# A change to a kernel

A Trainium2 kernel in raw Bass. Each change is traced through the code before it is run; then its result is given, and at the end why.

## The kernel

This version passes the check below. Parts that the changes do not touch are left out, as marked.

~~~python
from contextlib import ExitStack
import concourse.bass as bass
from concourse import mybir
P = 128
ALU = mybir.AluOpType
ACT = mybir.ActivationFunctionType
AX_X = mybir.AxisListType.X
F32 = mybir.dt.float32
F32R = mybir.dt.float32r
F16 = mybir.dt.float16
BF16 = mybir.dt.bfloat16
I32 = mybir.dt.int32
def build_xattn_moe(nc, x, ctx_in, wq, bq, wk, bk, wv, bv, wg, bg, w1, b1, w2, b2, out):
    NB, S, D = x.shape
    NE, _, F = w1.shape
    HEADS = 16
    HD = D // HEADS
    DC = D // P
    FC = F // P
    HC = HEADS // DC
    GH = 4
    NG = HEADS // GH
    VW = 32
    U = 4
    NU = NB // U
    N = NB * S
    TPE = N // P
    ITEM = 2 * P
    ROW = D + NE
    SKIP = 2 * N
    SCALE = 1.0 / HD ** 0.5
    TOPK = 2
    assert S == P and NU >= 2 and NE == 8
    x_v = x.rearrange("b s d -> s b d")
    out_v = out
    out_rows = out.rearrange("b s d -> (b s) d")
    w1_v = w1.rearrange("e (c p) f -> e p c f", p=P)
    w2_v = w2.rearrange("e (c p) d -> e p c d", p=P)
    table = nc.dram_tensor("token_table", [N, ROW], F32).ap()
    table_v = table.rearrange("(b s) d -> b s d", s=S)
    with ExitStack() as stack:
        def sb(name, shape, dt=F32):
            return stack.enter_context(nc.sbuf_tensor(name, shape, dt))
        def sem(name):
            return stack.enter_context(nc.semaphore(name))
        ident = sb("ident", [P, P])
        head_mask = sb("head_mask", [P, HC])
        earlier = sb("earlier", [P, P], BF16)
        ones_bf = sb("ones_bf", [P, P], BF16)
        iota_s = sb("iota_s", [P, P], F16)
        iota_c = sb("iota_c", [P, P], F16)
        codes = sb("codes", [P, U, NE])
        iota_i = sb("iota_i", [P, P], I32)
        codes_i = sb("codes_i", [P, U, NE], I32)
        tok_i = sb("tok_i", [P, NB], I32)
        tok1 = sb("tok1", [P, NB])
        minus_half = sb("minus_half", [P, NB])
        wq_sb = sb("wq_sb", [P, DC, D])
        wk_sb = sb("wk_sb", [P, DC, D])
        wv_sb = sb("wv_sb", [P, DC, D])
        wg_sb = sb("wg_sb", [P, DC, NE])
        bv_bc = sb("bv_bc", [P, D])
        bg_bc = sb("bg_bc", [P, NE])
        b2_bc = sb("b2_bc", [P, NE, D])
        NBR = NE * FC + 2 * DC
        bias_rows = sb("bias_rows", [NBR, P])
        bias_cols = sb("bias_cols", [P, NBR])
        x_all = sb("x_all", [P, NB, D])
        ctx_sb = sb("ctx_sb", [P, D])
        stats = sb("stats", [P, NB, 6])
        mv = sb("mv", [P, NB, 2])
        mean = sb("mean", [P, NB])
        rstd = sb("rstd", [P, NB])
        vare = sb("vare", [P, NB])
        xn = sb("xn", [P, D])
        xcT = sb("xcT", [P, 2 * DC, P])
        qkT = sb("qkT", [P, 2 * DC, P])
        kmask = sb("kmask", [P, DC, HC, P])
        v_ext = sb("v_ext", [P, HEADS, VW])
        negmax = sb("negmax", [P, HEADS])
        probs = sb("probs", [P, HEADS, P])
        pT = sb("pT", [P, 2, GH, P])
        oT_sb = sb("oT_sb", [P, NG, P])
        inv_sum = sb("inv_sum", [P, HEADS])
        att = sb("att", [P, D])
        x1 = sb("x1", [P, D])
        stats2 = sb("stats2", [P, 6])
        mv2 = sb("mv2", [P, 2])
        vare2 = sb("vare2", [P, 1])
        rstd2 = sb("rstd2", [P, 1])
        xn2 = sb("xn2", [P, D])
        xn2T = sb("xn2T", [P, DC, P])
        lg = sb("lg", [P, U, NE])
        lgs = sb("lgs", [P, U, NE])
        ex = sb("ex", [P, U, NE])
        lgm = sb("lgm", [P, U, NE])
        eq = sb("eq", [P, U, NE])
        biggest = sb("biggest", [P, TOPK, U])
        ex_sum = sb("ex_sum", [P, U])
        den = sb("den", [P, U])
        inv_den = sb("inv_den", [P, U])
        top = sb("top", [P, TOPK, U])
# ... lines 103 to 113 left out
        rank = sb("rank", [P, TOPK, U])
        rank_i = sb("rank_i", [P, TOPK, U], I32)
        tile_i = sb("tile_i", [P, TOPK, U], I32)
        slot_i = sb("slot_i", [P, TOPK, U], I32)
        slot_f = sb("slot_f", [P, TOPK, U])
        col_f = sb("col_f", [P, TOPK, U])
        hot_s = sb("hot_s", [P, TOPK * U, P], F16)
        hot_c = sb("hot_c", [P, TOPK * U, P], F16)
        ids = sb("ids", [P, NE * TPE])
        ids_f = sb("ids_f", [P, NE * TPE])
        ids_get = sb("ids_get", [P, NE * TPE], I32)
        ids_put = sb("ids_put", [P, NE * TPE], I32)
        cnt_f = sb("cnt_f", [P, NE])
        cnt_i = sb("cnt_i", [P, NE], I32)
        items = sb("items", [P, NE], I32)
        more_items = sb("more_items", [P, NE], I32)
        w1_raw = [sb(f"w1_raw{i}", [P, DC, F]) for i in range(2)]
        w2_raw = [sb(f"w2_raw{i}", [P, FC, D]) for i in range(2)]
        w1_hi = [sb(f"w1_hi{i}", [P, DC, F], F32R) for i in range(2)]
        w2_hi = [sb(f"w2_hi{i}", [P, FC, D], F32R) for i in range(2)]
        w1_lo = [sb(f"w1_lo{i}", [P, DC, F], F32R) for i in range(2)]
        w2_lo = [sb(f"w2_lo{i}", [P, FC, D], F32R) for i in range(2)]
        get_idx = sb("get_idx", [P, 2], I32)
        put_new = sb("put_new", [P, 2], I32)
        put_next = sb("put_next", [P, 2], I32)
        put_idx = sb("put_idx", [P, 2], I32)
        rows0 = sb("rows0", [P, ROW])
        rows1 = sb("rows1", [P, ROW])
        rows = [rows0, rows1]
        cw_next = sb("cw_next", [P, 2, NE])
        cw_now = sb("cw_now", [P, 2, NE])
        xT_hi = sb("xT_hi", [P, DC, ITEM], F32R)
        xT_lo = sb("xT_lo", [P, DC, ITEM], F32R)
        gelu_table = sb("gelu_table", [P, 1])
        bias_now = [sb(f"bias_now{i}", [P, FC]) for i in range(2)]
        h_chunk = sb("h_chunk", [P, 4, ITEM])
        hT_hi = sb("hT_hi", [P, FC, ITEM], F32R)
        hT_lo = sb("hT_lo", [P, FC, ITEM], F32R)
        yb = sb("yb", [P, 2, D])
        yw0 = sb("yw0", [P, D])
        yw1 = sb("yw1", [P, D])
        yw = [yw0, yw1]
        ps = stack.enter_context(nc.psum_tensor("ps", [P, 8, 512], F32))
        PT, OB, MB = 4, 6, 7
        RK = D
        x_in = [sem("x_in_first"), sem("x_in_rest")]
        ctx_s = sem("ctx_loaded")
        wts_in = sem("attn_weights_loaded")
        small_in = sem("bias_rows_loaded")
        bcast_in = sem("broadcast_biases_loaded")
        b2_in = sem("b2_loaded")
        consts = sem("constants_built")
        pool_step = sem("pool_step")
        bias_ps = sem("biases_transposed")
        dve_step = sem("dve_step")
        stats_done = sem("ln1_stats_done")
        rstd_done = sem("ln1_rstd_done")
        xn_done = sem("xn_done")
        xcT_ps = sem("xcT_in_psum")
        xcT_sb = sem("xcT_in_sbuf")
        qk_ps = sem("qk_in_psum")
        qk_sb = sem("qk_in_sbuf")
        v_ps = sem("v_in_psum")
        v_sb = sem("v_in_sbuf")
        kmask_s = sem("kmask_done")
        s_ps = sem("scores_in_psum")
        max_s = sem("negmax_done")
        exp_s = sem("probs_done")
        pT_ps = sem("pT_in_psum")
        pT_dve = sem("pT_copied_by_dve")
        pT_act = sem("pT_copied_by_act")
        pv_s = sem("pv_in_psum")
        o_sb = sem("oT_in_sbuf")
        o_ps = sem("o_in_psum")
        x1_s = sem("x1_done")
        x1_out = sem("x1_stored")
        var2_s = sem("ln2_var_done")
        rstd2_s = sem("ln2_rstd_done")
        xn2_s = sem("xn2_done")
        xn2_out = sem("xn2_stored")
# ... lines 194 to 215 left out
        h_ps = sem("hidden_in_psum")
        h_act = sem("hidden_gelu_done")
        hi_done = sem("weights_high_parts_done")
        lo1_done = sem("w1_low_part_done")
        lo2_done = sem("w2_low_part_done")
        bias_s = sem("expert_bias_copied")
        xt_hi = sem("item_high_part_done")
        h_hi = sem("hidden_high_parts_done")
        h_sb = sem("hidden_pairs_split")
        y_ps = sem("y_in_psum")
        y_b = sem("y_biased")
        y_s = sem("y_scaled")
        cw_moved = sem("cw_moved")
        put_s = sem("rows_added")
        put_q = sem("put_queue_moved")
        block = stack.enter_context(nc.Block())
        wait_registers = {}
        def wait_alone(eng, signal, value):
            if not isinstance(value, int):
                if eng.engine not in wait_registers:
                    wait_registers[eng.engine] = eng.alloc_register(f"wait_value_{len(wait_registers)}")
                eng.reg_mov(wait_registers[eng.engine], value)
                value = wait_registers[eng.engine]
            eng.wait_ge(consts, 1)
            eng.wait_ge(signal, value)
        def groups(eng, body):
            body(0, False)
            with eng.Fori(1, NU - 1) as q:
                body(q, False)
            body(NU - 1, True)
        @block.sync
        def _(sp):
            sp.dma_start(x_all[:, 0:U, :], x_v[:, 0:U, :]).then_inc(x_in[0], 16)
            sp.dma_start(ctx_sb[:], ctx_in[0]).then_inc(ctx_s, 16)
            sp.dma_start(x_all[:, U:, :], x_v[:, U:, :]).then_inc(x_in[1], 16)
            for b in range(2):
                sp.wait_ge(xcT_ps, b + 1)
                sp.dma_start(ctx_sb[:], ctx_in[b + 1]).then_inc(ctx_s, 16)
            def store_cw(q):
                sp.wait_ge(cw_s, q + 1)
                sp.dma_start(table_v[bass.ds(q * U, U), :, D:ROW].rearrange("b s e -> s b e"),
                             cw[:]).then_inc(cw_out, 16)
            def body(q, last):
                for u in range(U):
                    b = q * U + u
                    sp.wait_ge(x1_s, b + 1)
                    sp.dma_start(out_v[bass.ds(b, 1)].rearrange("o s d -> (o s) d"), x1[:]).then_inc(x1_out, 16)
                    sp.wait_ge(xn2_s, b + 1)
                    sp.dma_start(table_v[bass.ds(b, 1), :, 0:D].rearrange("o s d -> (o s) d"),
                                 xn2[:]).then_inc(xn2_out, 16)
                    if not (last and u >= U - 3):
                        sp.wait_ge(xcT_ps, b + 3)
                        sp.dma_start(ctx_sb[:], ctx_in[bass.ds(b + 3, 1)].rearrange("o s d -> (o s) d")
                                     ).then_inc(ctx_s, 16)
                    if u == 3 and not (isinstance(q, int) and q == 0):
                        store_cw(q - 1)
            groups(sp, body)
            store_cw(NU - 1)
            sp.wait_ge(x1_out, NB * 16)
            sp.wait_ge(xn2_out, NB * 16)
            sp.wait_ge(cw_out, (NU + 1) * 16)
            sp.wait_ge(gat, 32)
            with sp.Fori(0, NE // 2 - 1) as pair:
                for par in range(2):
                    sp.wait_ge(lo1_done, pair * 2 + (par + 1))
                    sp.wait_ge(lo2_done, pair * 2 + (par + 1))
                    e = pair * 2 + (par + 2)
                    sp.dma_start(w1_raw[par][:], w1_v[bass.ds(e, 1)].rearrange("o p c f -> (o p) c f")
                                 ).then_inc(w_in[par], 16)
                    sp.dma_start(w2_raw[par][:], w2_v[bass.ds(e, 1)].rearrange("o p c d -> (o p) c d")
                                 ).then_inc(w_in[par], 16)
            sp.wait_ge(lists, 1)
            done = sp.alloc_register("sp_items_done")
            sp.reg_mov(done, 0)
            for e in range(NE):
                n = sp.value_load(items[0:1, e:e + 1], min_val=2, max_val=N // ITEM)
                sp.reg_add(done, done, n)
            total = sp.snap(done)
            wait_alone(sp, put_s, (total + 3) * 32)
        @block.tensor
        def _(pe):
            def rank_group(q):
                pe.wait_ge(pick_s, q + 1)
                rk = ps[:, MB, RK:RK + U * NE]
                pk = picked[:].rearrange("p u e -> p (u e)")
                pe.matmul(rk, earlier[:], pk, start=True, stop=False)
                for d in range(1, U):
                    pe.matmul(rk[:, d * NE:], ones_bf[:], pk[:, :(U - d) * NE], start=False, stop=False)
                for u in range(U):
                    m = pe.matmul(rk[:, u * NE:(u + 1) * NE], ones_bf[:], run[:], start=False, stop=(u == U - 1))
                m.then_inc(rank_ps, 1)
            def place_ids(q):
                pe.wait_ge(hot_s_done, q + 1)
                for k in range(TOPK * U):
                    m = pe.matmul(ps[:, MB, 384:512], hot_s[:, k, :], hot_c[:, k, :],
                                  start=(k == 0), stop=(k == TOPK * U - 1))
                m.then_inc(ids_ps, 1)
            def turn_inputs(b):
                pe.wait_ge(consts, 1)
                pe.wait_ge(xn_done, b + 1)
                pe.wait_ge(ctx_s, (b + 1) * 16)
                if isinstance(b, int) and b == 0:
                    pass
                else:
                    pe.wait_ge(v_sb, b)
                for j in range(2 * DC):
                    src = xn if j < DC else ctx_sb
                    m = pe.transpose(ps[:, MB, j * P:(j + 1) * P], src[:, (j % DC) * P:(j % DC + 1) * P], ident[:])
                m.then_inc(xcT_ps, 1)
            def project_qk(b):
                pe.wait_ge(xcT_sb, b + 1)
                if isinstance(b, int) and b == 0:
                    pe.wait_ge(wts_in, 64)
                for j in range(2 * DC):
                    w = wq_sb if j < DC else wk_sb
                    src = 0 if j < DC else DC
                    for c in range(DC):
                        m = pe.matmul(ps[:, OB, j * P:(j + 1) * P], w[:, c, (j % DC) * P:(j % DC + 1) * P],
                                      xcT[:, src + c, :], start=(c == 0), stop=(c == DC - 1))
                m.then_inc(qk_ps, 1)
            def project_v(b):
                for c in range(DC):
                    m = pe.matmul(ps[:, MB, 0:D], xcT[:, DC + c, :], wv_sb[:, c, :],
                                  start=(c == 0), stop=(c == DC - 1))
                m.then_inc(v_ps, 1)
            def scores(b, chunks=range(DC)):
                pe.wait_ge(qk_sb, b + 1)
                for c in chunks:
                    pe.wait_ge(kmask_s, b * DC + c + 1)
                    for g in range(HC // GH):
                        m = pe.matmul(ps[:, c * (HC // GH) + g, :], qkT[:, c, :],
                                      kmask[:, c, g * GH:(g + 1) * GH, :], start=True, stop=True)
                    m.then_inc(s_ps, 1)
            def turn_probs(b, g):
                pe.wait_ge(exp_s, b * NG + g + 1)
                if g >= 2:
                    pe.wait_ge(pT_act if g % 2 else pT_dve, b * (NG // 2) + g // 2)
                elif g == 1 and not (isinstance(b, int) and b == 0):
                    pe.wait_ge(lg_read, b)
                for i in range(GH):
                    m = pe.transpose(ps[:, PT + g % 2, i * P:(i + 1) * P], probs[:, g * GH + i, :], ident[:])
                m.then_inc(pT_ps, 1)
            def times_v(b, g, more1):
                pe.wait_ge(pT_act if g % 2 else pT_dve, b * (NG // 2) + g // 2 + 1)
                if g == 0:
                    pe.wait_ge(v_sb, b + 1)
                    if more1:
                        pe.wait_ge(qk_sb, b + 2)
                for i in range(GH):
                    m = pe.matmul(ps[i * VW:(i + 1) * VW, OB, g * P:(g + 1) * P],
                                  v_ext[:, g * GH + i, :], pT[:, g % 2, i, :], start=True, stop=True,
                                  tile_position=(0, i * VW))
                m.then_inc(pv_s, 1)
            def body(q, last):
                for u in range(U):
                    b = q * U + u
                    more1 = not (last and u >= U - 1)
                    more2 = not (last and u >= U - 2)
                    turn_probs(b, 0)
                    turn_probs(b, 1)
                    for g in range(NG):
                        times_v(b, g, more1)
                        if g + 2 < NG:
                            turn_probs(b, g + 2)
                    if more1:
                        scores(b + 1, [0])
                    if more2:
                        if u == 2 and not (isinstance(q, int) and q == 0):
                            pe.wait_ge(rank_read, q)
                        if u == 0 and not (isinstance(q, int) and q == 0):
                            pe.wait_ge(ids_s, q)
                        turn_inputs(b + 2)
                    pe.wait_ge(o_sb, b + 1)
                    for g in range(NG):
                        m = pe.transpose(ps[:, PT, g * P:(g + 1) * P], oT_sb[:, g, :], ident[:])
                    m.then_inc(o_ps, 1)
                    if more1:
                        scores(b + 1, range(1, DC))
                    if more2:
                        project_qk(b + 2)
                    pe.wait_ge(xn2_s, b + 1)
                    for c in range(DC):
                        m = pe.transpose(ps[:, PT + 1, c * P:(c + 1) * P], xn2[:, c * P:(c + 1) * P], ident[:])
                    m.then_inc(xn2T_ps, 1)
                    if more2:
                        project_v(b + 2)
                    pe.wait_ge(xn2T_sb, b + 1)
                    for c in range(DC):
                        m = pe.matmul(ps[:, PT + 1, D + u * NE:D + (u + 1) * NE], xn2T[:, c, :], wg_sb[:, c, :],
                                      start=(c == 0), stop=(c == DC - 1))
                    m.then_inc(lg_ps, 1)
                    if u == 1 and not (isinstance(q, int) and q == 0):
                        rank_group(q - 1)
                    if u == 3 and not (isinstance(q, int) and q == 0):
                        place_ids(q - 1)
            pe.wait_ge(consts, 1)
            pe.wait_ge(small_in, 48)
            pe.transpose(ps[:, PT, 0:NBR], bias_rows[:], ident[0:NBR, 0:NBR]).then_inc(bias_ps, 1)
            turn_inputs(0)
            project_qk(0)
            project_v(0)
            turn_inputs(1)
            scores(0)
            project_qk(1)
            project_v(1)
            groups(pe, body)
            rank_group(NU - 1)
            pe.wait_ge(ids_s, NU)
            place_ids(NU - 1)
            pe.wait_ge(run_s, 1)
            pe.matmul(ps[:, PT + 1, 0:NE], ones_bf[:], picks[:], start=True, stop=True).then_inc(cnt_ps, 1)
            g = pe.alloc_register("pe_item")
            pe.reg_mov(g, 1)
            chunks = pe.alloc_register("pe_chunks")
            pe.reg_mov(chunks, 0)
            pairs = pe.alloc_register("pe_pairs")
            pe.reg_mov(pairs, 0)
            def turn_item(k):
                pe.wait_ge(gat, k * 32)
                pe.wait_ge(xt_sb, k)
                for half in range(2):
                    for c in range(DC):
                        m = pe.transpose(ps[:, OB, c * ITEM + half * P:c * ITEM + (half + 1) * P],
                                         rows[half][:, c * P:(c + 1) * P], ident[:])
                m.then_inc(xt_ps, 1)
            pe.wait_ge(lists, 1)
            turn_item(1)
            with pe.Fori(0, NE // 2) as pair:
                for par in range(2):
                    n = pe.value_load(items[0:1, bass.ds(pair * 2 + par, 1)], min_val=2, max_val=N // ITEM)
                    wait_alone(pe, lo1_done, pair * 2 + (par + 1))
                    with pe.Fori(0, n) as _i:
                        k = pe.snap(g)
                        hc = pe.snap(chunks)
                        hp = pe.snap(pairs)
# ... lines 451 to 457 left out
                                hidden = ps[:, f % 4, 0:ITEM]
                                pe.matmul(hidden, w_hi, xT_lo[:, c, :], start=(c == 0), stop=False)
                                pe.matmul(hidden, w_lo, xT_hi[:, c, :], start=False, stop=False)
                                m = pe.matmul(hidden, w_hi, xT_hi[:, c, :], start=False, stop=(c == DC - 1))
                            m.then_inc(h_ps, 1)
                        turn_item(k + 1)
                        pe.wait_ge(lo2_done, pair * 2 + (par + 1))
                        pe.wait_ge(y_s, k + 1)
                        for f in range(FC):
                            if f % 2 == 0:
                                pe.wait_ge(h_sb, hp + f // 2 + 3)
                            for half in range(2):
                                y = ps[:, PT + half, 0:D]
                                h_lo_f = hT_lo[:, f, half * P:(half + 1) * P]
                                h_hi_f = hT_hi[:, f, half * P:(half + 1) * P]
                                pe.matmul(y, h_lo_f, w2_hi[par][:, f, :], start=(f == 0), stop=False)
                                pe.matmul(y, h_hi_f, w2_lo[par][:, f, :], start=False, stop=False)
                                m = pe.matmul(y, h_hi_f, w2_hi[par][:, f, :], start=False, stop=(f == FC - 1))
                        m.then_inc(y_ps, 1)
                        pe.reg_add(g, g, 1)
                        pe.reg_add(chunks, chunks, FC)
                        pe.reg_add(pairs, pairs, FC // 2)
        @block.scalar
        def _(act):
            act.dma_start(bias_rows[0:NE * FC, :], b1.rearrange("e (f p) -> (e f) p", p=P)).then_inc(small_in, 16)
            act.dma_start(bias_rows[NE * FC:NE * FC + DC, :], bq.rearrange("(c p) -> c p", p=P)).then_inc(small_in, 16)
            act.dma_start(bias_rows[NE * FC + DC:NBR, :], bk.rearrange("(c p) -> c p", p=P)).then_inc(small_in, 16)
            act.dma_start(wq_sb[:], wq.rearrange("(c p) n -> p c n", p=P)).then_inc(wts_in, 16)
            act.dma_start(wk_sb[:], wk.rearrange("(c p) n -> p c n", p=P)).then_inc(wts_in, 16)
            act.dma_start(wv_sb[:], wv.rearrange("(c p) n -> p c n", p=P)).then_inc(wts_in, 16)
            act.dma_start(wg_sb[:], wg.rearrange("(c p) n -> p c n", p=P)).then_inc(wts_in, 16)
            act.dma_start(bv_bc[:], bv.partition_broadcast(P)).then_inc(bcast_in, 16)
            act.dma_start(bg_bc[:], bg.partition_broadcast(P)).then_inc(bcast_in, 16)
            act.dma_start(b2_bc[:], b2.partition_broadcast(P)).then_inc(b2_in, 16)
            for par in range(2):
                act.dma_start(w1_raw[par][:], w1_v[par]).then_inc(w_in[par], 16)
                act.dma_start(w2_raw[par][:], w2_v[par]).then_inc(w_in[par], 16)
            def copy_xcT(b):
                act.wait_ge(xcT_ps, b + 1)
                act.copy(xcT[:], ps[:, MB, :].rearrange("p (j n) -> p j n", j=2 * DC)).then_inc(xcT_sb, 1)
            def round_weights(par, loads):
                act.wait_ge(w_in[par], loads)
                act.copy(w1_hi[par][:], w1_raw[par][:])
                act.copy(w2_hi[par][:], w2_raw[par][:]).then_inc(hi_done, 1)
            def router_exp(q):
                act.wait_ge(lg_s, q + 1)
                act.activation(ex[:], lgs[:], ACT.Exp).then_inc(ex_s, 1)
            def exp_probs(b):
                for g in range(NG):
                    act.wait_ge(max_s, b * NG + g + 1)
                    for h in range(g * GH, (g + 1) * GH):
                        m = act.activation(probs[:, h, :], ps[:, g, (h % GH) * P:(h % GH + 1) * P], ACT.Exp,
                                           bias=negmax[:, h:h + 1])
                    m.then_inc(exp_s, 1)
            def body(q, last):
                for u in range(U):
                    b = q * U + u
                    for g in (1, 3):
                        act.wait_ge(pT_ps, b * NG + g + 1)
                        if g == 3:
                            act.wait_ge(pv_s, b * NG + 2)
                        act.copy(pT[:, 1, :, :], ps[:, PT + 1, :].rearrange("p (i n) -> p i n", i=GH)
                                 ).then_inc(pT_act, 1)
                    act.wait_ge(pv_s, (b + 1) * NG)
                    act.copy(oT_sb[:], ps[:, OB, :].rearrange("p (g n) -> p g n", g=NG)).then_inc(o_sb, 1)
                    if not (last and u >= U - 2):
                        copy_xcT(b + 2)
                    if not (last and u >= U - 1):
                        exp_probs(b + 1)
                    if u == 0 and not (isinstance(q, int) and q == 0):
                        router_exp(q - 1)
                    if last and u == U - 2:
                        round_weights(0, 32)
            copy_xcT(0)
            copy_xcT(1)
            exp_probs(0)
            groups(act, body)
            router_exp(NU - 1)
            g = act.alloc_register("act_chunks")
            act.reg_mov(g, 0)
            def gelu_item(par):
                k = act.snap(g)
                for f in range(FC):
                    act.wait_ge(h_ps, k + f + 1)
                    if f % 2 == 0:
                        act.wait_ge(h_sb, act.snap(p) + f // 2 + 1)
                    act.activation(h_chunk[:, f % 4, :], ps[:, f % 4, 0:ITEM], ACT.Gelu_apprx_tanh,
                                   bias=bias_now[par][:, f:f + 1]).then_inc(h_act, 1)
                act.reg_add(g, g, FC)
                act.reg_add(p, p, FC // 2)
            def expert(e, pair, par, last):
                n = act.value_load(more_items[0:1, bass.ds(e, 1)], min_val=1, max_val=N // ITEM - 1)
                act.wait_ge(bias_s, e + 1)
                gelu_item(par)
                if not last:
                    round_weights(1 - par, (pair + par + 1) * 32)
                with act.Fori(0, n) as _i:
                    gelu_item(par)
            p = act.alloc_register("act_pairs")
            act.reg_mov(p, 0)
            act.activation(gelu_table[:], head_mask[:, 0:1], ACT.Gelu_apprx_tanh)
            act.wait_ge(lists, 1)
            with act.Fori(0, NE // 2 - 1) as pair:
                for par in range(2):
                    expert(pair * 2 + par, pair, par, False)
            for par in range(2):
                expert(NE - 2 + par, NE // 2 - 1, par, par == 1)
        @block.vector
        def _(dve):
            ROUTE_STEPS = 31
            PER_GROUP = 4 * U + ROUTE_STEPS
            step = [0]
            base = [0]
            def did(m):
                step[0] += 1
                m.then_inc(dve_step, 1)
            def settle(own=False):
                if own:
                    wait_alone(dve, dve_step, base[0] + step[0])
                else:
                    dve.wait_ge(dve_step, base[0] + step[0])
            def ln1_stats(first, end):
                for b in range(first, end):
                    did(dve.bn_stats(stats[:, b, :], x_all[:, b, :]))
                settle()
                for b in range(first, end):
                    did(dve.bn_aggr(mv[:, b, :], stats[:, b, :]))
                settle()
                did(dve.tensor_copy(mean[:, first:end], mv[:, first:end, 0:1].rearrange("p b o -> p (b o)")))
                dve.tensor_scalar(vare[:, first:end], mv[:, first:end, 1:2].rearrange("p b o -> p (b o)"),
                                  1e-5, None, ALU.add).then_inc(stats_done, 1)
            def normalise(b):
                dve.wait_ge(rstd_done, 1 if isinstance(b, int) and b < U else 2)
                if isinstance(b, int) and b == 0:
                    pass
                else:
                    dve.wait_ge(xcT_ps, b)
                dve.tensor_scalar(xn[:], x_all[:, bass.ds(b, 1), :].rearrange("p o d -> p (o d)"),
                                  mean[:, bass.ds(b, 1)], rstd[:, bass.ds(b, 1)],
                                  ALU.subtract, ALU.mult).then_inc(xn_done, 1)
            def copy_qk(b):
                dve.wait_ge(qk_ps, b + 1)
                if not (isinstance(b, int) and b == 0):
                    dve.wait_ge(s_ps, b * DC)
                    dve.wait_ge(kmask_s, b * DC)
                dve.tensor_tensor(qkT[:], ps[:, OB, :].rearrange("p (j n) -> p j n", j=2 * DC),
                                  bias_cols[:, NE * FC:NBR].unsqueeze(2).to_broadcast([P, 2 * DC, P]),
                                  ALU.add).then_inc(qk_sb, 1)
            def copy_v(b):
                dve.wait_ge(v_ps, b + 1)
                if not (isinstance(b, int) and b == 0):
                    dve.wait_ge(pv_s, b * NG)
                dve.tensor_tensor(v_ext[:, :, 0:HD], ps[:, MB, 0:D].rearrange("p (h n) -> p h n", h=HEADS),
                                  bv_bc[:].rearrange("p (h n) -> p h n", h=HEADS), ALU.add).then_inc(v_sb, 1)
            def row_max(b, g, n=1):
                dve.wait_ge(s_ps, b * DC + g * DC // NG + 1)
                if g == 0 and not (isinstance(b, int) and b == 0):
                    dve.wait_ge(exp_s, b * NG)
                dve.tensor_reduce(negmax[:, g * GH:(g + n) * GH],
                                  ps[:, g:g + n, :].rearrange("p g (h n) -> p (g h) n", h=GH),
                                  AX_X, ALU.max, negate=True).then_inc(max_s, n)
            def body(q, last):
                step[0] = 0
                base[0] = first_steps + (0 if isinstance(q, int) and q == 0 else q * PER_GROUP - ROUTE_STEPS)
                for u in range(U):
                    b = q * U + u
# ... lines 624 to 648 left out
                    if not (isinstance(q, int) and q == 0 and u == 0):
                        dve.wait_ge(x1_out, b * 16)
                    dve.tensor_tensor(x1[:], att[:], x_all[:, bass.ds(b, 1), :].rearrange("p o d -> p (o d)"),
                                      ALU.add).then_inc(x1_s, 1)
                    dve.wait_ge(x1_s, b + 1)
# ... lines 654 to 678 left out
            def bc(ap):
                return ap.unsqueeze(2).to_broadcast([P, U, NE])
            def experts(ap):
                return ap.rearrange("p k u -> p (k u)").unsqueeze(2).to_broadcast([P, TOPK * U, NE])
            def flat(ap):
                return ap.rearrange("p k u e -> p (k u) e")
            def route(q, u, place):
                if u == 0:
# ... lines 687 to 690 left out
                    elif place == 2:
                        route_mask()
                    else:
                        second_equals()
                elif u == 1:
# ... lines 696 to 699 left out
                    elif place == 2:
                        route_terms(q)
                    else:
                        route_sums()
                elif u == 2:
# ... lines 705 to 708 left out
                    elif place == 2:
                        route_weights(q)
                        route_places()
                    else:
                        route_split()
                else:
                    k, first = place // 2, place % 2 * (U // 2)
                    if place == 0:
# ... lines 717 to 720 left out
            def route_shift(q):
                dve.wait_ge(lg_read, (q + 1) * U)
                largest(0, lg)
                dve.tensor_tensor(lgs[:], lg[:], bc(biggest[:, 0, :]), ALU.subtract).then_inc(lg_s, 1)
                did(dve.tensor_tensor(eq[:], lg[:], bc(biggest[:, 0, :]), ALU.is_equal))
            def route_mask():
                did(dve.scalar_tensor_tensor(lgm[:], onehot[:, 0], -1e30, lg[:], ALU.mult, ALU.add))
                settle()
                largest(1, lgm)
            def second_equals():
                did(dve.tensor_tensor(eq[:], lgm[:], bc(biggest[:, 1, :]), ALU.is_equal))
            def route_pick(q):
                dve.wait_ge(rank_ps, q + 1)
                did(dve.tensor_copy(run[:], picks[:]))
                did(dve.tensor_tensor(picked[:], onehot[:, 0], onehot[:, 1], ALU.add))
                settle()
                did(dve.tensor_tensor(pick_sums[:, 0], picked[:, 0], picked[:, 1], ALU.add))
                dve.tensor_tensor(pick_sums[:, 1], picked[:, 2], picked[:, 3], ALU.add).then_inc(pick_s, 1)
                dve.wait_ge(pick_s, q + 1)
            def route_terms(q):
                dve.wait_ge(ex_s, q + 1)
                did(dve.tensor_reduce(ex_sum[:], ex[:], AX_X, ALU.add))
                for k in range(TOPK):
                    did(dve.tensor_tensor(oht[:, k], onehot[:, k], ex[:], ALU.mult))
                settle()
            def route_sums():
                did(dve.tensor_reduce(top[:], oht[:], AX_X, ALU.add))
                did(dve.tensor_tensor(pick_sums[:, 0], pick_sums[:, 0], pick_sums[:, 1], ALU.add))
                settle()
                did(dve.tensor_tensor(picks[:], run[:], pick_sums[:, 0], ALU.add))
                did(dve.tensor_tensor(den[:], top[:, 0, :], top[:, 1, :], ALU.add))
                settle()
            def route_inverse():
                did(dve.scalar_tensor_tensor(den[:], ex_sum[:], 1e-8, den[:], ALU.mult, ALU.add))
                settle()
                did(dve.reciprocal(inv_den[:], den[:]))
                settle()
            def route_ranks(q):
                dve.wait_ge(rank_ps, q + 2)
                rk = ps[:, MB, RK:RK + U * NE].rearrange("p (u e) -> p u e", u=U)
                for k in range(TOPK):
                    m = dve.tensor_tensor(ohr[:, k], onehot[:, k], rk, ALU.mult)
                m.then_inc(rank_read, 1)
                dve.wait_ge(rank_read, q + 1)
            def route_weights(q):
                did(dve.tensor_tensor(wtop[:], top[:], inv_den[:].unsqueeze(1).to_broadcast([P, TOPK, U]), ALU.mult))
                settle()
                did(dve.tensor_tensor(flat(ohw[:]), flat(onehot[:]), experts(wtop[:]), ALU.mult))
                settle()
                dve.wait_ge(cw_out, (q + 1) * 16)
                dve.tensor_tensor(cw[:], ohw[:, 0], ohw[:, 1], ALU.add).then_inc(cw_s, 1)
            def route_places():
                did(dve.tensor_reduce(rank[:], ohr[:], AX_X, ALU.add))
                settle()
                did(dve.tensor_copy(rank_i[:], rank[:]))
                settle()
            def route_split():
                did(dve.tensor_scalar(tile_i[:], rank_i[:], 7, None, ALU.arith_shift_right))
                did(dve.tensor_scalar(slot_i[:], rank_i[:], P - 1, None, ALU.bitwise_and))
                settle()
            def route_columns():
                did(dve.tensor_copy(slot_f[:], slot_i[:]))
                did(dve.scalar_tensor_tensor(col_f[:], code[:], -float(TPE), tile_i[:], ALU.mult, ALU.add))
                settle()
            def largest(k, values):
                did(dve.tensor_reduce(biggest[:, k, :], values[:], AX_X, ALU.max))
                settle()
            def first_of_equals(k):
                settle()
                did(dve.tensor_tensor(eq[:], eq[:], codes[:], ALU.mult))
                settle()
                did(dve.tensor_reduce(code[:, k, :], eq[:], AX_X, ALU.max))
                settle()
                did(dve.tensor_tensor(onehot[:, k], codes[:], bc(code[:, k, :]), ALU.is_equal))
                settle()
            def one_hots(q, k, first, end):
                for u in range(first, end):
                    dve.tensor_scalar(hot_s[:, k * U + u, :], iota_s[:], slot_f[:, k, u:u + 1], None, ALU.is_equal)
                    m = dve.tensor_scalar(hot_c[:, k * U + u, :], iota_c[:], col_f[:, k, u:u + 1],
                                          tok1[:, bass.ds(q * U + u, 1)], ALU.is_equal, ALU.mult)
                return m
            def route_add(q):
                dve.wait_ge(ids_ps, q + 1)
                dve.wait_ge(ids_s, q + 1)
                dve.tensor_tensor(ids[:], ids[:], ps[:, MB, 384:512], ALU.add).then_inc(ids_s, 1)
# ... lines 806 to 813 left out
            did(dve.memset(v_ext[:, :, HD:HD + 1], 1.0))
            dve.wait_ge(x_in[0], 16)
            ln1_stats(0, U)
            dve.wait_ge(bias_ps, 1)
            did(dve.tensor_copy(bias_cols[:], ps[:, PT, 0:NBR]))
            dve.wait_ge(consts, 1)
            settle()
            normalise(0)
# ... lines 822 to 826 left out
            for g in range(HC // GH, NG):
                row_max(0, g)
            dve.wait_ge(x_in[1], 16)
            ln1_stats(U, NB)
            copy_qk(1)
            first_steps = step[0]
            counts = []
            def counted(q, last):
                body(q, last)
                counts.append(step[0])
# ... lines 837 to 877 left out
            def take_item(k):
                dve.wait_ge(xt_ps, k)
                for half in range(2):
                    dve.tensor_copy(cw_next[:, half, :], rows[half][:, D:ROW])
                turned = ps[:, OB, :].rearrange("p (c n) -> p c n", c=DC)
                dve.tensor_copy(xT_hi[:], turned).then_inc(xt_hi, 1)
                dve.wait_ge(xt_hi, k)
                dve.tensor_tensor(xT_lo[:], turned, xT_hi[:].bitcast(F32), ALU.subtract).then_inc(xt_sb, 1)
            dve.wait_ge(lists, 1)
            take_item(1)
            def item(e):
# ... lines 889 to 904 left out
                for half in range(2):
                    m = dve.tensor_tensor(yb[:, half, :], ps[:, PT + half, 0:D],
                                          b2_bc[:, bass.ds(e, 1), :].rearrange("p o d -> p (o d)"), ALU.add)
                m.then_inc(y_b, 1)
                dve.wait_ge(y_b, k)
                dve.wait_ge(put_s, (k + 2) * 32)
                for half in range(2):
                    m = dve.tensor_scalar(yw[half][:], yb[:, half, :],
                                          cw_now[:, half, bass.ds(e, 1)], None, ALU.mult)
                m.then_inc(y_s, 1)
                dve.reg_add(g, g, 1)
                dve.reg_add(pairs, pairs, FC // 2)
            def take_bias(e, par):
                dve.tensor_copy(bias_now[par][:], bias_cols[:, bass.ds(e * FC, FC)]).then_inc(bias_s, 1)
            def expert(e, par, first=False, last=False):
                n = dve.value_load(items[0:1, bass.ds(e, 1)], min_val=2, max_val=N // ITEM)
                if not last:
                    take_bias(e + 1, 1 - par)
                if not first:
                    dve.wait_ge(hi_done, e + 1)
                    dve.tensor_tensor(w2_lo[par][:], w2_raw[par][:], w2_hi[par][:].bitcast(F32), ALU.subtract
                                      ).then_inc(lo2_done, 1)
                with dve.Fori(0, n) as _i:
                    item(e)
            take_bias(0, 0)
            dve.wait_ge(b2_in, 16)
            expert(0, 0, first=True)
            with dve.Fori(0, NE // 2 - 1) as pair:
# ... lines 933 to 936 left out
        def _(pool):
            n = [0]
            def did(m):
                n[0] += 1
                m.then_inc(pool_step, 1)
            def settle():
                pool.wait_ge(pool_step, n[0])
            did(pool.memset(ident[:], 0.0))
            did(pool.memset(head_mask[:], SCALE))
            did(pool.memset(ones_bf[:], 1.0))
            did(pool.memset(minus_half[:], -0.5))
            did(pool.iota(iota_i[:], pattern=[[1, P]], base=0, channel_multiplier=0))
            did(pool.iota(codes_i[:], pattern=[[0, U], [-1, NE]], base=NE, channel_multiplier=0))
# ... lines 950 to 953 left out
            did(pool.affine_select(out=earlier[:], in_=ones_bf[:], compare_op=ALU.is_gt, fill=0.0, base=0,
                                   pattern=[[1, P]], channel_multiplier=-1))
            did(pool.affine_select(out=head_mask[:], in_=head_mask[:], compare_op=ALU.is_ge, fill=0.0, base=0,
                                   pattern=[[-HD, HC]], channel_multiplier=1))
            did(pool.tensor_copy(iota_s[:], iota_i[:]))
# ... lines 959 to 961 left out
            did(pool.tensor_scalar(iota_c[:], iota_s[:], -float(NE * TPE), None, ALU.add))
            did(pool.affine_select(out=head_mask[:], in_=head_mask[:], compare_op=ALU.is_ge, fill=0.0, base=HD - 1,
                                   pattern=[[HD, HC]], channel_multiplier=-1))
            settle()
            pool.memset(yw[0][:], 0.0).then_inc(consts, 1)
            def ln1_rstd(part, first, end):
                pool.wait_ge(stats_done, part + 1)
                pool.tensor_tensor(rstd[:, first:end], vare[:, first:end], minus_half[:, first:end], ALU.pow
                                   ).then_inc(rstd_done, 1)
            def mask_keys(b):
                pool.wait_ge(qk_sb, b + 1)
                for c in range(DC):
                    pool.tensor_tensor(kmask[:, c, :, :], qkT[:, DC + c:DC + c + 1, :].to_broadcast([P, HC, P]),
                                       head_mask[:].unsqueeze(2).to_broadcast([P, HC, P]), ALU.mult
                                       ).then_inc(kmask_s, 1)
            def body(q, last):
                for u in range(U):
                    b = q * U + u
                    pool.wait_ge(var2_s, b + 1)
                    pool.tensor_tensor(rstd2[:], vare2[:], minus_half[:, 0:1], ALU.pow).then_inc(rstd2_s, 1)
                    if not (last and u >= U - 2):
                        pool.wait_ge(s_ps, (b + 2) * DC)
                        mask_keys(b + 2)
            def add_rows():
                for half in range(2):
                    pool.indirect_dma_start(out_rows, bass.IndirectOffsetOnAxis(put_idx[:, half:half + 1], 0),
                                            yw[half][:], None, bounds_check=N - 1, oob_is_err=False,
                                            compute_op=ALU.add).then_inc(put_s, 16)
# ... lines 990 to 998 left out
            pool.wait_ge(pool_step, n[0] + 1)
            pool.wait_ge(consts, 1)
            add_rows()
            groups(pool, body)
            def w1_low_part(par, e):
                wait_alone(pool, hi_done, e + 1)
                pool.tensor_tensor(w1_lo[par][:], w1_raw[par][:], w1_hi[par][:].bitcast(F32), ALU.subtract
                                   ).then_inc(lo1_done, 1)
# ... lines 1007 to 1015 left out
            def get_rows():
                for half in range(2):
                    pool.indirect_dma_start(rows[half][:], None, table,
                                            bass.IndirectOffsetOnAxis(get_idx[:, half:half + 1], 0)
                                            ).then_inc(gat, 16)
            def put_rows(k, col):
                wait_alone(pool, put_s, k * 32)
                wait_alone(pool, put_q, k * 3)
                pool.tensor_copy(put_idx[:], put_next[:]).then_inc(put_q, 1)
                wait_alone(pool, put_q, k * 3 + 1)
                pool.tensor_copy(put_next[:], put_new[:]).then_inc(put_q, 1)
                wait_alone(pool, put_q, k * 3 + 2)
                pool.tensor_copy(put_new[:], ids_put[:, bass.ds(col, 2)]).then_inc(put_q, 1)
                wait_alone(pool, y_s, k)
                add_rows()
            def item(e, i, par=None):
                k = pool.snap(g)
                col = e * TPE + i * 2
                wait_alone(pool, xt_sb, k)
                pool.tensor_copy(get_idx[:], ids_get[:, bass.ds(col, 2)]).then_inc(idx_s, 1)
                wait_alone(pool, idx_s, k)
                get_rows()
                put_rows(k, col)
                if par is not None:
                    w1_low_part(par, e)
                pool.reg_add(g, g, 1)
            def expert(e, par):
                m = pool.value_load(more_items[0:1, bass.ds(e, 1)], min_val=1, max_val=N // ITEM - 1)
                item(e, 0, par)
                with pool.Fori(0, m) as i:
                    item(e, i + 1)
# ... lines 1047 to 1057 left out
_INS = ["x", "ctx_1024", "L0_xattn_wq", "L0_xattn_bq", "L0_xattn_wk", "L0_xattn_bk", "L0_xattn_wv", "L0_xattn_bv",
        "L0_ffn_Wg", "L0_ffn_bg", "L0_ffn_W1", "L0_ffn_b1", "L0_ffn_W2", "L0_ffn_b2"]
def kernel(**inputs):
# ... lines 1061 to 1066 left out
    for name in _INS:
        a = _np.ascontiguousarray(inputs[name])
        arrays[f"in_{name}"] = a
        args.append(nc.dram_tensor(f"in_{name}", a.shape, _mybir.dt.from_np(a.dtype), kind="ExternalInput").ap())
    shape = arrays["in_x"].shape
    args.append(nc.dram_tensor("out_0", shape, _mybir.dt.float32, kind="ExternalOutput").ap())
# ... lines 1073 to 1076 left out
~~~

## The check

Each version is built for the chip and then run in the instruction-level simulator with its race detector on. The run must end, and the outputs must be finite and agree with the reference within bounds. A version can fail by a data race, a semaphore race, a deadlock, NaN or inf, wrong values, a read of memory that it has not written, or a refusal by the build. The simulator fills memory that was never written with NaN and refuses most reads of bytes that still belong to an earlier tile. The race detector takes semaphore waits and drains, with what follows from them, as order. Queue order serves between TensorE's matmuls and transposes, except in the row-tile case below; on another engine it does not order a compute instruction's write after an earlier compute instruction's read, whatever the distance. It also counts as data races, when nothing orders them, two engines on one PSUM bank and 32-partition quadrant, reads included; two matmuls from different row tiles of one tiling mode into one bank and quadrant; and two Pool instructions in which different Q7 cores both read or both write the same 16 partitions, the cores being counted from each operand's start partition. A wait on an engine's compute instruction covers its earlier compute instructions. Most reads of SBUF or PSUM bytes last written under another tensor's name are refused, padding included.

## Change 1, to the kernel above

~~~diff
--- before.py
+++ after.py
@@ -66,7 +66,7 @@
         bias_rows = sb("bias_rows", [NBR, P])
         bias_cols = sb("bias_cols", [P, NBR])
         x_all = sb("x_all", [P, NB, D])
-        ctx_sb = sb("ctx_sb", [P, D])
+        ctx_sb = [sb(f"ctx_sb{i}", [P, D]) for i in range(2)]
         stats = sb("stats", [P, NB, 6])
         mv = sb("mv", [P, NB, 2])
         mean = sb("mean", [P, NB])
@@ -144,7 +144,7 @@
         cw_now = sb("cw_now", [P, 2, NE])
         xT_hi = sb("xT_hi", [P, DC, ITEM], F32R)
         xT_lo = sb("xT_lo", [P, DC, ITEM], F32R)
-        gelu_table = sb("gelu_table", [P, 1])
+        act_table = sb("act_table", [P, 1])
         bias_now = [sb(f"bias_now{i}", [P, FC]) for i in range(2)]
         h_chunk = sb("h_chunk", [P, 4, ITEM])
         hT_hi = sb("hT_hi", [P, FC, ITEM], F32R)
@@ -157,7 +157,7 @@
         PT, OB, MB = 4, 6, 7
         RK = D
         x_in = [sem("x_in_first"), sem("x_in_rest")]
-        ctx_s = sem("ctx_loaded")
+        ctx_s = [sem("even_ctx_loaded"), sem("odd_ctx_loaded")]
         wts_in = sem("attn_weights_loaded")
         small_in = sem("bias_rows_loaded")
         bcast_in = sem("broadcast_biases_loaded")
@@ -246,11 +246,10 @@
         @block.sync
         def _(sp):
             sp.dma_start(x_all[:, 0:U, :], x_v[:, 0:U, :]).then_inc(x_in[0], 16)
-            sp.dma_start(ctx_sb[:], ctx_in[0]).then_inc(ctx_s, 16)
-            sp.dma_start(x_all[:, U:, :], x_v[:, U:, :]).then_inc(x_in[1], 16)
             for b in range(2):
-                sp.wait_ge(xcT_ps, b + 1)
-                sp.dma_start(ctx_sb[:], ctx_in[b + 1]).then_inc(ctx_s, 16)
+                sp.dma_start(ctx_sb[b][:], ctx_in[b]).then_inc(ctx_s[b], 16)
+            sp.wait_ge(xcT_ps, 1)
+            sp.dma_start(ctx_sb[0][:], ctx_in[2]).then_inc(ctx_s[0], 16)
             def store_cw(q):
                 sp.wait_ge(cw_s, q + 1)
                 sp.dma_start(table_v[bass.ds(q * U, U), :, D:ROW].rearrange("b s e -> s b e"),
@@ -264,9 +263,9 @@
                     sp.dma_start(table_v[bass.ds(b, 1), :, 0:D].rearrange("o s d -> (o s) d"),
                                  xn2[:]).then_inc(xn2_out, 16)
                     if not (last and u >= U - 3):
-                        sp.wait_ge(xcT_ps, b + 3)
-                        sp.dma_start(ctx_sb[:], ctx_in[bass.ds(b + 3, 1)].rearrange("o s d -> (o s) d")
-                                     ).then_inc(ctx_s, 16)
+                        sp.wait_ge(xcT_ps, b + 2)
+                        sp.dma_start(ctx_sb[(u + 1) % 2][:], ctx_in[bass.ds(b + 3, 1)].rearrange("o s d -> (o s) d")
+                                     ).then_inc(ctx_s[(u + 1) % 2], 16)
                     if u == 3 and not (isinstance(q, int) and q == 0):
                         store_cw(q - 1)
             groups(sp, body)
@@ -310,16 +309,16 @@
                     m = pe.matmul(ps[:, MB, 384:512], hot_s[:, k, :], hot_c[:, k, :],
                                   start=(k == 0), stop=(k == TOPK * U - 1))
                 m.then_inc(ids_ps, 1)
-            def turn_inputs(b):
+            def turn_inputs(b, par, loads):
                 pe.wait_ge(consts, 1)
                 pe.wait_ge(xn_done, b + 1)
-                pe.wait_ge(ctx_s, (b + 1) * 16)
+                pe.wait_ge(ctx_s[par], loads * 16)
                 if isinstance(b, int) and b == 0:
                     pass
                 else:
                     pe.wait_ge(v_sb, b)
                 for j in range(2 * DC):
-                    src = xn if j < DC else ctx_sb
+                    src = xn if j < DC else ctx_sb[par]
                     m = pe.transpose(ps[:, MB, j * P:(j + 1) * P], src[:, (j % DC) * P:(j % DC + 1) * P], ident[:])
                 m.then_inc(xcT_ps, 1)
             def project_qk(b):
@@ -384,7 +383,7 @@
                             pe.wait_ge(rank_read, q)
                         if u == 0 and not (isinstance(q, int) and q == 0):
                             pe.wait_ge(ids_s, q)
-                        turn_inputs(b + 2)
+                        turn_inputs(b + 2, u % 2, q * (U // 2) + (u // 2 + 2))
                     pe.wait_ge(o_sb, b + 1)
                     for g in range(NG):
                         m = pe.transpose(ps[:, PT, g * P:(g + 1) * P], oT_sb[:, g, :], ident[:])
@@ -411,10 +410,10 @@
             pe.wait_ge(consts, 1)
             pe.wait_ge(small_in, 48)
             pe.transpose(ps[:, PT, 0:NBR], bias_rows[:], ident[0:NBR, 0:NBR]).then_inc(bias_ps, 1)
-            turn_inputs(0)
+            turn_inputs(0, 0, 1)
             project_qk(0)
             project_v(0)
-            turn_inputs(1)
+            turn_inputs(1, 1, 1)
             scores(0)
             project_qk(1)
             project_v(1)
@@ -488,10 +487,11 @@
             act.dma_start(wg_sb[:], wg.rearrange("(c p) n -> p c n", p=P)).then_inc(wts_in, 16)
             act.dma_start(bv_bc[:], bv.partition_broadcast(P)).then_inc(bcast_in, 16)
             act.dma_start(bg_bc[:], bg.partition_broadcast(P)).then_inc(bcast_in, 16)
-            act.dma_start(b2_bc[:], b2.partition_broadcast(P)).then_inc(b2_in, 16)
+            act.dma_start(x_all[:, U:, :], x_v[:, U:, :]).then_inc(x_in[1], 16)
             for par in range(2):
                 act.dma_start(w1_raw[par][:], w1_v[par]).then_inc(w_in[par], 16)
                 act.dma_start(w2_raw[par][:], w2_v[par]).then_inc(w_in[par], 16)
+            act.dma_start(b2_bc[:], b2.partition_broadcast(P)).then_inc(b2_in, 16)
             def copy_xcT(b):
                 act.wait_ge(xcT_ps, b + 1)
                 act.copy(xcT[:], ps[:, MB, :].rearrange("p (j n) -> p j n", j=2 * DC)).then_inc(xcT_sb, 1)
@@ -528,6 +528,8 @@
                         router_exp(q - 1)
                     if last and u == U - 2:
                         round_weights(0, 32)
+            act.wait_ge(consts, 1)
+            act.activation(act_table[:], minus_half[:, 0:1], ACT.Exp)
             copy_xcT(0)
             copy_xcT(1)
             exp_probs(0)
@@ -555,7 +557,7 @@
                     gelu_item(par)
             p = act.alloc_register("act_pairs")
             act.reg_mov(p, 0)
-            act.activation(gelu_table[:], head_mask[:, 0:1], ACT.Gelu_apprx_tanh)
+            act.activation(act_table[:], head_mask[:, 0:1], ACT.Gelu_apprx_tanh)
             act.wait_ge(lists, 1)
             with act.Fori(0, NE // 2 - 1) as pair:
                 for par in range(2):
~~~

### Trace

1. The hunks in order.
- `ctx_sb` becomes two [P, D] tensors.
- `gelu_table` is renamed `act_table`.
- `ctx_s` becomes two semaphores.
- SP prologue: contexts 0 and 1 load at once, context 2 loads after `xcT_ps` 1, and the second `x_all` load leaves SP.
- SP body: context b+3 goes to buffer (u+1)%2 after `xcT_ps` b+2 instead of b+3.
- `turn_inputs` takes `par` and `loads`, used in PE's body and prologue.
- ACT queue: the `x_all[:, U:, :]` load takes the place of the `b2_bc` load, which goes last.
- ACT: a wait on `consts` and an Exp of `minus_half` into `act_table` come before `copy_xcT(0)`, and the later Gelu writes `act_table` too.

2. Shapes. `xcT` with 2*DC blocks of 128 columns fills one 512-column bank, so DC = 2 and D = 256. `ids` is added to 128 columns, so NE*TPE = 128, TPE = 16, N = 2048, NB = 16 and NU = 4, with U = 4.

3. Does each context land in the buffer its reader names? Context 0 goes to buffer 0, 1 to buffer 1, 2 to buffer 0. In body b, context b+3 goes to `ctx_sb[(u + 1) % 2]`; q*4 is even, so the parity of b+3 is (u+1)%2. b = 0 sends context 3 to buffer 1, b = 1 sends 4 to buffer 0, b = 6 (q=1, u=2) sends 9 to buffer 1. The reader is `turn_inputs(b + 2, u % 2, ...)`: b = 7 reads context 9 with u = 3, buffer 1. Writer and reader agree.

4. Do the load counts fit? Context n is load n//2 + 1 of its parity. The argument is q*2 + u//2 + 2. For q=0: u=0 (context 2) gives 2; u=1 (context 3) gives 2; u=2 (context 4) gives 3; u=3 (context 5) gives 3. For q=1, u=3, context 9 gives 2+1+2 = 5, and 9//2+1 = 5. For q=3, u=1, context 15 gives 6+0+2 = 8, and 15//2+1 = 8. The prologue calls use 1 and 1, awaiting 16 on each semaphore. Every count is exact.

5. Can a load overwrite a context PE still reads? Context b+3 replaces b+1. `sp.wait_ge(xcT_ps, b + 2)` is met by `turn_inputs(b+1)`, whose last transpose carries the increment. Context 3 waits for 2, the turn of context 1; context 15 (b = 12) waits for 14, the turn of context 13. Context 2 waits for 1, the turn of context 0. The relaxed threshold is exactly the one that two buffers need.

6. Can two loads in flight fill one semaphore? The Trainium skill's page "DMA: Bandwidth & Descriptors" warns that two DMAs in flight on one semaphore can meet a wait with mixed increments. On `ctx_s[1]`, load 2 (context 3) follows `xcT_ps` 2, and the turn giving 2 first executed `pe.wait_ge(ctx_s[par], 16)`. So load 1 is complete before load 2 is issued, and this repeats for every later load. Contexts 0 and 1, now in flight together, have separate semaphores. This hazard does not arise.

7. Does SP's earlier wait drop an order something else used? In body b SP still waits for `x1_s` b+1 and `xn2_s` b+1 before the context load, and `store_cw` keeps its place. The only lost facts are about `xcT_ps`, which PE itself produces. For the prologue, `turn_inputs(1)` may find its context early, but it still has `v_sb` 1 before it writes bank MB, and ACT's read of MB was finished when `project_qk(0)` waited on `xcT_sb` 1. `xn` is rewritten by `normalise(1)` only after `xcT_ps` 1.

8. Can SP or PE block? SP's first wait is `xcT_ps` 1, from `turn_inputs(0)`, which needs `consts`, `xn_done` 1 and `ctx_s[0]` 16; `xn` comes from `x_in[0]`, already issued. In body b SP needs `xcT_ps` b+2, which PE raises in body b-1 (or the prologue), before the `xn2_s` that SP has just awaited. PE's turn of b+2 needs the load that SP issues in body b-1, or context 2 from the prologue. The last group skips u = 1, 2, 3, and context 15 is u = 0. No cycle forms.

9. Moved loads on ACT. `x_all[:, U:, :]` is read after `dve.wait_ge(x_in[1], 16)`, and `x_in[1]` has this one increment of 16 among the printed lines. It shares no bytes with the U = 4 first columns. `b2_bc` is guarded by `dve.wait_ge(b2_in, 16)` before `expert(0, 0, first=True)`. The `w_in[par]` totals stay 32 each. These DMAs precede ACT's new wait, so the wait cannot hold them.

10. The new Exp. Who wrote `minus_half`? `did(pool.memset(minus_half[:], -0.5))`, then `settle()`, then the memset carrying `consts`. `act.wait_ge(consts, 1)` thus covers it. The printed constant path needs nothing from ACT, so the wait ends; part of the builder of constants is left out. Input [P, 1] and output [P, 1] are float32 in SBUF, legal for ScalarE; exp(-0.5) is finite and nobody reads it. Nothing changes `minus_half` afterwards.

11. Both Exp and Gelu write `act_table`. Is that an unordered pair of writes on ACT? After the Exp comes `copy_xcT(0)` with `xcT_sb` 1. PE awaits it in `project_qk(0)` and afterwards raises `xcT_ps` to 2 in `turn_inputs(1)`; `copy_xcT(1)` awaits 2. A wait on an engine's compute instruction covers its earlier compute instructions, so the Exp write is complete long before the Gelu. The pair is ordered by semaphores.

12. Does a table switch disturb results? `exp_probs` is Exp and the item phase is Gelu. The skill's ScalarE page says that the compiler back end places a load before each activation that needs one; the warm-up changes only when a load happens.

13. Space, since the second context adds 1,024 bytes per partition. F is not printed; with F = 1024 (FC = 8) the declarations sum so: through `top`, 71,592 with one context; `rank` to `col_f` 192; `hot` 4,096; `ids` four 2,048; counts 128; twelve weight tensors 98,304; indices 32; rows 2,112; `cw` 128; `xT` 4,096; table 4; `bias_now` 64; `h_chunk` 4,096; `hT` 16,384; `yb` and `yw` 4,096. That is 207,372. Eleven declarations are left out; the names used (`onehot`, `oht`, `ohr`, `ohw`, `cw`, `picks` and so on) suggest about 1,400. With the new 1,024 the sum is near 209,800, against about 208 KiB = 212,992. Padding of small tensors takes perhaps another 1,400, so some room is left, though the sum rests on F and unseen lines. A smaller F leaves far more.

14. Registers and semaphores. One more semaphore is small against the 256 on the core, of which some are reserved. PE's load wait has the form q*32 + constant, with fewer distinct values than before. Parity is a Python integer, so list indexing is legal inside `Fori`.

15. Forecast. The riskiest new access is the load of context b+3 into the buffer just used for b+1, closed by `sp.wait_ge(xcT_ps, b + 2)`. The counts match through context 15, the Exp input is covered by `consts`, and the double write of `act_table` is ordered through PE. The residual doubt is space and left-out lines that might name the old tensors. A pass is expected.

Verdict before the run: it passes the check (chance of passing: 91 in 100).

### Result

The version passed the check.

## Why change 1 passed

A near version failed with a semaphore race:

~~~text
SemaphoreRace: PE (I-338) waits for semaphore $102 ctx_loaded >= 16, which can be met by SP (I-53) (incremented it to 16) and also by SP (I-54) (incremented it to 32): on hardware the wait may pass after either.
~~~

From that version to this one (the hunks that bear on the fault; 3 others are left out):

~~~diff
--- before.py
+++ after.py
@@ -158,5 +158,5 @@
         RK = D
         x_in = [sem("x_in_first"), sem("x_in_rest")]
-        ctx_s = sem("ctx_loaded")
+        ctx_s = [sem("even_ctx_loaded"), sem("odd_ctx_loaded")]
         wts_in = sem("attn_weights_loaded")
         small_in = sem("bias_rows_loaded")
@@ -248,7 +248,7 @@
             sp.dma_start(x_all[:, 0:U, :], x_v[:, 0:U, :]).then_inc(x_in[0], 16)
             for b in range(2):
-                sp.dma_start(ctx_sb[b][:], ctx_in[b]).then_inc(ctx_s, 16)
+                sp.dma_start(ctx_sb[b][:], ctx_in[b]).then_inc(ctx_s[b], 16)
             sp.wait_ge(xcT_ps, 1)
-            sp.dma_start(ctx_sb[0][:], ctx_in[2]).then_inc(ctx_s, 16)
+            sp.dma_start(ctx_sb[0][:], ctx_in[2]).then_inc(ctx_s[0], 16)
             def store_cw(q):
                 sp.wait_ge(cw_s, q + 1)
@@ -266,5 +266,5 @@
                         sp.wait_ge(xcT_ps, b + 2)
                         sp.dma_start(ctx_sb[(u + 1) % 2][:], ctx_in[bass.ds(b + 3, 1)].rearrange("o s d -> (o s) d")
-                                     ).then_inc(ctx_s, 16)
+                                     ).then_inc(ctx_s[(u + 1) % 2], 16)
                     if u == 3 and not (isinstance(q, int) and q == 0):
                         store_cw(q - 1)
@@ -310,8 +310,8 @@
                                   start=(k == 0), stop=(k == TOPK * U - 1))
                 m.then_inc(ids_ps, 1)
-            def turn_inputs(b, par):
+            def turn_inputs(b, par, loads):
                 pe.wait_ge(consts, 1)
                 pe.wait_ge(xn_done, b + 1)
-                pe.wait_ge(ctx_s, (b + 1) * 16)
+                pe.wait_ge(ctx_s[par], loads * 16)
                 if isinstance(b, int) and b == 0:
                     pass
@@ -384,5 +384,5 @@
                         if u == 0 and not (isinstance(q, int) and q == 0):
                             pe.wait_ge(ids_s, q)
-                        turn_inputs(b + 2, u % 2)
+                        turn_inputs(b + 2, u % 2, q * (U // 2) + (u // 2 + 2))
                     pe.wait_ge(o_sb, b + 1)
                     for g in range(NG):
@@ -411,8 +411,8 @@
             pe.wait_ge(small_in, 48)
             pe.transpose(ps[:, PT, 0:NBR], bias_rows[:], ident[0:NBR, 0:NBR]).then_inc(bias_ps, 1)
-            turn_inputs(0, 0)
+            turn_inputs(0, 0, 1)
             project_qk(0)
             project_v(0)
-            turn_inputs(1, 1)
+            turn_inputs(1, 1, 1)
             scores(0)
             project_qk(1)
~~~

The easiest place to break was the pair of context loads that SP now issues back to back: `sp.dma_start(ctx_sb[b][:], ctx_in[b]).then_inc(ctx_s[b], 16)`. Context 0 raises `ctx_s[0]`, context 1 raises `ctx_s[1]`, and `pe.wait_ge(ctx_s[par], loads * 16)` counts one parity only.

The near version put both on one `ctx_loaded`. Its message says that PE's wait for >= 16 can be met by SP (I-53) or SP (I-54): the two loads have no order, so 16 does not prove that context 0 has landed. That wait is likely the one in `turn_inputs` for b = 0. The rule is in the message, and the Trainium skill's DMA page gives it for the chip: one semaphore per in-flight slot.

Within one parity, load n+1 starts only after the turn that awaited load n. For context 3, `sp.wait_ge(xcT_ps, b + 2)` needs 2, raised by the turn of context 1 after `ctx_s[1]` reached 16. The same wait protects the buffer from being overwritten. The old kernel could use one semaphore because SP awaited `xcT_ps` b + 1 before each next prologue load, and b + 3 in the body.

The trace in hindsight. The forecast was right. Step 6 decided it: it named the shared-semaphore hazard and closed it with separate semaphores and the `xcT_ps` waits; steps 4 and 5 supply the counts and the buffer reuse. The near version's message confirms that hazard.



Recounted: context 9 needs load 5, context 15 needs load 8, and the printed declarations sum to 207,372 bytes with F = 1024. Step 13 rested on that guessed F, on guessed sizes for the omitted tensors and on guessed padding; steps 9 and 10 touch omitted lines. The pass settles that the kernel builds and fits, and that no omitted line breaks on the renamed or split objects.

To carry over. When a single buffer with one DMA semaphore becomes two buffers loaded ahead, check that loads now in flight together and awaited one by one raise different semaphores, and that each next load of a parity is issued only after a wait for the previous one, by the reader or by another engine, has passed. Then recount the per-parity wait values for the first, a middle and the last trip.
